# A change to a kernel

A Trainium2 kernel in raw Bass. Each change is traced through the code before it is run; then its result is given, and at the end why.

## The inputs

From the reference program:

~~~python
kernel_name = 'mk_audio_tower_d4_tok_aud1d256_r4_574c9d'
~~~

The reference program's inputs, by name, type and shape:

~~~text
x: float32 [64, 4000]
L0_attn_Wq: float32 [64, 64]
L0_attn_bq: float32 [64]
L0_attn_Wk: float32 [64, 64]
L0_attn_bk: float32 [64]
L0_attn_Wv: float32 [64, 64]
L0_attn_bv: float32 [64]
L0_attn_Wo: float32 [64, 64]
L0_attn_bo: float32 [64]
L0_ffn_Wr: float32 [64, 8]
L0_ffn_br: float32 [8]
L0_ffn_W1: float32 [8, 64, 128]
L0_ffn_b1: float32 [8, 128]
L0_ffn_W2: float32 [8, 128, 64]
L0_ffn_b2: float32 [8, 64]
L0_ffn_gamma: float32 [64]
L0_ffn_beta: float32 [64]
L1_attn_W_Q: float32 [64, 64]
L1_attn_W_K: float32 [64, 64]
L1_attn_W_V: float32 [64, 64]
L1_ffn_ln1_w: float32 [64]
L1_ffn_ln2_w: float32 [64]
L1_ffn_wq: float32 [64, 64]
L1_ffn_wk: float32 [32, 64]
L1_ffn_wv: float32 [32, 64]
L1_ffn_wo: float32 [64, 64]
L1_ffn_router_w: float32 [8, 64]
L1_ffn_w1: float32 [8, 170, 64]
L1_ffn_w2: float32 [8, 64, 170]
L1_ffn_w3: float32 [8, 170, 64]
L2_attn_W_embed: float32 [3, 192, 64]
L2_attn_b_embed: float32 [3, 192]
L2_attn_W_out: float32 [64, 192]
L2_attn_b_out: float32 [64]
L2_ffn_attention_mask: float32 [8, 1, 1, 1024]
L2_ffn_wr: float32 [64, 1]
L2_ffn_br: float32 [1]
L2_ffn_w1: float32 [64, 256]
L2_ffn_b1: float32 [256]
L2_ffn_w2: float32 [256, 64]
L2_ffn_b2: float32 [64]
L3_attn_Wqkv: float32 [64, 1536]
L3_attn_Wout: float32 [512, 64]
L3_attn_bout: float32 [64]
L3_ffn_gate_w: float32 [64, 8]
L3_ffn_gate_b: float32 [8]
L3_ffn_w1: float32 [8, 64, 256]
L3_ffn_b1: float32 [8, 256]
L3_ffn_w2: float32 [8, 256, 64]
L3_ffn_b2: float32 [8, 64]
~~~

## The kernel

This version passes the check below. Parts that the changes do not touch are left out, as marked.

~~~python
import math
from contextlib import ExitStack
import numpy as np
import concourse.bass as bass
from concourse import mybir
F32 = mybir.dt.float32
BF16 = mybir.dt.bfloat16
ALU = mybir.AluOpType
ACT = mybir.ActivationFunctionType
AX = mybir.AxisListType
BATCH, SAMPLES = 64, 4000
C = 64
POINTS = 4 * (SAMPLES - 1) + 1
T = (POINTS - 64) // 64 + 1
PT = 125
OFF = T - PT
ROWS = (OFF, PT)
PAIRS = BATCH // 2
# ... lines 19 to 22 left out
PER = {
# ... lines 24 to 28 left out
    "att0.exp_ready": 8,
    "att0.kept": 2,
    "att0.loaded": 2,
    "att0.m_done": 2,
    "att0.max_ready": 8,
    "att0.mean_stored": 2,
    "att0.qm_ready": 2,
    "att0.s_done": 8,
# ... lines 37 to 53 stand in the diff
    "att2.kept": 6,
    "att2.loaded": 6,
    "att2.stored": 6,
    "att3.exp_ready": 16,
    "att3.kept": 2,
    "att3.loaded": 2,
    "att3.max_ready": 16,
# ... lines 61 to 66 left out
    "att3.s_done": 16,
# ... lines 68 to 123 left out
        self.key = f"{stage}.{name}"
# ... lines 125 to 130 left out
    def one(self):
        self.fired += 1
        return self.sem, self.unit
    def after(self, i, k=None):
        k = self.per - 1 if k is None else k
        return self.sem, (i * self.per + (self.per + k + 2)) * self.unit
# ... lines 137 to 144 left out
        self.key, self.start = f"{stage}.{name}", start
# ... lines 146 to 148 left out
    def one(self, u):
        self.fired += 1
        return self.sems[u], 16
    def after(self, n, u):
        return self.sems[u], (n - u) * (8 * self.per) + 16 * self.per + self.start
    def lagging(self, n, u):
        return self.sems[u], (n - u) * (8 * self.per) + 16
class Stage:
# ... lines 157 to 162 left out
    def __exit__(self, *e):
# ... lines 164 to 168 left out
        sems = [x for s in self.events.values() for x in (s.sems if isinstance(s, TransferEvents) else [s.sem])]
# ... lines 170 to 180 left out
    def sb(self, name, shape, dt=F32):
        return self.ctx.enter_context(self.nc.sbuf_tensor(f"{self.name}_{name}", shape, dt))
# ... lines 183 to 214 left out
class Norm:
    def __init__(self, st, rows, groups, bodies=1, name="norm"):
# ... lines 217 to 225 left out
        self.variance = st.event(name + "_variance", bodies=bodies)
# ... lines 227 to 233 left out
    def scale(self, v, i, k, x, out, eps, chain):
# ... lines 235 to 252 left out
def stage_tokenizer(nc, A, h):
# ... lines 254 to 262 left out
    with Stage(nc, "tok") as st:
# ... lines 264 to 295 left out
        with st.block() as block:
# ... lines 297 to 353 left out
            def _(a):
                a.wait_ge(*memset_done.after(0))
                for s in range(SLOTS):
                    if s < GROUPS:
# ... lines 358 to 364 left out
                        a.activation(gauss[:, u, :], gauss[:, u, :], ACT.Exp, bias=bias[:, 2:3],
                                     scale=-0.5).then_inc(*kernels_done.one())
# ... lines 367 to 439 left out
def pipelined(engine, front, main, steps=None):
    for step in [()] if steps is None else [(s,) for s in range(steps)]:
# ... lines 442 to 448 left out
class HalfNorm:
    def __init__(self, st, bodies, name="norm", rows=PT, groups=4, ways=1, about=True):
# ... lines 451 to 464 left out
        self.variance = st.event(name + "_variance", bodies=bodies)
# ... lines 466 to 496 left out
    def scale(self, g, n, out, way=0):
# ... lines 498 to 500 left out
def waves(engine, parts, steps, period=2):
    depth = len(parts)
    def slot(s, u):
        for step in range(steps):
# ... lines 505 to 517 left out
def since(n, first):
    return not isinstance(n, int) or n >= first
def upto(n):
    return min(n, PAIRS - 1) if isinstance(n, int) else n
# ... lines 522 to 539 left out
    def __init__(self, st, twice=False, tiles=2, rows=PT):
        self.st, self.twice = st, twice
        self.tiles = tiles
        self.F = st.sb("F", [rows, 2, tiles, 2, C])
        self.X = st.sb("X", [rows, 2, tiles, 2, C])
# ... lines 545 to 548 left out
        self.norm = Norm(st, rows, 2 * tiles, bodies=BODIES)
# ... lines 550 to 557 left out
        self.xT_ready = st.event("xT_ready", bodies=BODIES)
# ... lines 559 to 563 left out
    def stream(self, sp, src, dst, beside=None, after=None):
# ... lines 565 to 621 left out
        ins = self.norm.scale(v, n, 0, self.norm.xc[:, :, :], g4(self.xn[:, u, :, :, 0:C]), 1e-5, self.front_vec)
# ... lines 623 to 664 left out
def stage_attention0(nc, A, h, mean_dram):
    H, D = 4, 16
    DV = D + 1
    ROOM = 128 // H
    STEPS = 8
    WAVES = 8
    with Stage(nc, "att0") as st:
        norm = HalfNorm(st, bodies=WAVES)
        tail = HalfNorm(st, bodies=WAVES, name="tail")
        F = st.sb("F", [PT, 2, 2, 2, C])
        X = st.sb("X", [PT, 2, 2, 2, C])
# ... lines 676 to 678 left out
        ident16 = st.sb("ident16", [128, 128], BF16)
# ... lines 680 to 687 left out
        qT = st.sb("qT", [128, 2, 2, T])
        kT = st.sb("kT", [128, 2, 2, T])
        qmT = st.sb("qmT", [128, 2, T])
        V = st.sb("V", [PT, 2, 2, 2 * H, 32])
        M = st.sb("M", [PT, 2, 2, H, 32])
# ... lines 693 to 700 left out
        pS = st.psum("pS", [PT, 4, 512])
# ... lines 702 to 756 left out
                def pre(n, u, step):
                    if step == 3:
                        g.wait_ge(*xn_ready.before(n))
                        norm.center(g, n, g4(F[:, u, :, :, :]))
                def proj(n, u, step):
                    if step == 0:
                        norm.power(g, n)
                        g.wait_ge(*xT_done.before(n))
                        norm.scale(g, n, g4(xn[:, :, :, :])).then_inc(*xn_ready.one())
# ... lines 766 to 813 left out
                def by_query(n, u, s):
                    b, r = s // H, 32 * (s % H)
                    if s == 0:
                        pe.wait_ge(*k_ready.after(n))
                    pe.wait_ge(*max_ready.after(n, s - 2))
                    for t in range(2):
                        ins = pe.matmul(pS[:, 2 + s % 2, t * T:t * T + T], qT[r:r + ROOM, u, b, t * OFF:t * OFF + PT],
                                        kT[r:r + ROOM, u, b, :], start=True, stop=True, tile_position=(r, 0))
                    ins.then_inc(*s_done.one())
# ... lines 823 to 837 left out
                def by_key(n, u, s):
                    b, r = s // H, 32 * ((s + 2) % H)
                    if s % H == 0:
                        pe.wait_ge(*qm_ready.after(n, b))
                    pe.wait_ge(*exp_ready.after(n, s - 2))
                    for t in range(2):
                        ins = pe.matmul(pS[:, s % 2, t * T:t * T + T], kT[r:r + ROOM, u, b, t * OFF:t * OFF + PT],
                                        qmT[r:r + ROOM, b, :], start=True, stop=True, tile_position=(r, 0))
                    ins.then_inc(*st_done.one())
# ... lines 847 to 910 left out
                def pre(n, u, step):
                    if step == 5:
                        norm.square_scalar(a, n)
                def proj(n, u, step):
                    if step == 7:
                        a.wait_ge(*qk_done.after(n))
                        a.activation(qT[:, u, :, :], pQ[:, :, 0:T], ACT.Identity, bias=bqk[:, 0:1])
                        a.activation(kT[:, u, :, :], pQ[:, :, T:2 * T], ACT.Identity, bias=bqk[:, 1:2]).then_inc(
                            *k_ready.one())
# ... lines 920 to 949 left out
                def pre(n, u, step):
                    if step == 3:
                        v.wait_ge(*loaded.after(n, u))
                        norm.sums(v, n, g4(F[:, u, :, :, :]))
                    if step == 7:
                        norm.spread(v, n, 1e-5)
                def proj(n, u, step):
                    if step == 5:
                        v.wait_ge(*xT_done.after(n))
                        v.tensor_scalar(xT[:, u, :], pO[:, 0:T], -10000.0, 10000.0, ALU.max, ALU.min).then_inc(
                            *xT_ready.one())
# ... lines 961 to 1131 left out
def stage_ffn0(nc, A, h, extra, gates, chosen):
    E, F = EXPERTS, 128
    STEPS, PERIOD, WAVES = 4, 8, 16
    with Stage(nc, "ffn0") as st:
        norm = HalfNorm(st, bodies=WAVES)
# ... lines 1137 to 1170 left out
        def nothing(n, u, step):
            pass
        with st.block() as block:
# ... lines 1174 to 1220 left out
            def _(g):
                g.wait_ge(*memset_done.after(0))
                g.wait_ge(*const_loaded.after(0))
                def pre(n, u, step):
                    if step == 1:
                        g.wait_ge(*xn_ready.before(n))
                        norm.center(g, n, g4(Fi[:, u, :, :, :]))
                def proj(n, u, step):
                    if step == 0:
                        norm.power(g, n)
                    if step == 1:
                        if since(n, 4):
                            g.wait_ge(*acc_ready.after(n - 4))
                            g.wait_ge(*xT_done.after(n - 4))
                        norm.scale(g, n, g4(xn[:, u % 4, :, :, :])).then_inc(*xn_ready.one())
# ... lines 1236 to 1245 left out
                def ends(n, u, step):
# ... lines 1247 to 1252 left out
                def last(n, u, step):
# ... lines 1254 to 1262 left out
            def _(pe):
                pe.wait_ge(*const_loaded.after(0))
                def proj(n, u, step):
                    if step == 2:
                        pe.wait_ge(*xn_ready.after(n))
                        pe.wait_ge(*xT_ready.before(n))
                        st.held(pe)
                        for t in range(2):
                            ins = pe.transpose(pX[:, t * OFF:t * OFF + ROWS[t]],
                                               xn[0:ROWS[t], u % 4, t, :, :].rearrange("p b c -> p (b c)"),
                                               ident[0:ROWS[t], 0:ROWS[t]])
                        ins.then_inc(*xT_done.one())
# ... lines 1275 to 1296 left out
                def post(n, u, step):
# ... lines 1298 to 1306 left out
            def _(a):
                def pre(n, u, step):
                    if step == 2:
                        norm.square_scalar(a, n)
                def proj(n, u, step):
                    if step == 3:
                        a.wait_ge(*xT_done.after(n))
                        a.wait_ge(*hid_done.before(n))
                        a.activation(xT[:, :], pX[:, 0:T], ACT.Copy).then_inc(*xT_ready.one())
# ... lines 1316 to 1325 left out
                def post(n, u, step):
# ... lines 1327 to 1331 left out
                def ends(n, u, step):
# ... lines 1333 to 1338 left out
            def _(v):
# ... lines 1340 to 1342 left out
                def pre(n, u, step):
                    if step == 0:
                        v.wait_ge(*loaded.after(n, u % 2))
                        norm.sums(v, n, g4(Fi[:, u, :, :, :]))
                    if step == 3:
                        norm.spread(v, n, 1e-5)
                def proj(n, u, step):
                    if step == 2:
                        if since(n, 2):
                            v.wait_ge(*yT_ready.after(n - 2))
                        v.tensor_copy(own[:, u % 2, :], extra[:, bass.ds(n, 1), :].rearrange(
                            "p o k -> p (o k)")).then_inc(*own_ready.one())
                def post(n, u, step):
# ... lines 1356 to 1365 left out
                def ends(n, u, step):
# ... lines 1367 to 1373 left out
                def last(n, u, step):
# ... lines 1375 to 1389 left out
LOW = T + PT
def stage_retention1(nc, A, h):
    STEPS, WAVES, ROUNDS = 4, 4, 6
    with Stage(nc, "ret1") as st:
        norm = HalfNorm(st, bodies=WAVES)
        F = st.sb("F", [PT, 2, 2, 2, C])
        X = st.sb("X", [PT, 2, 2, 2, C])
# ... lines 1397 to 1405 left out
        V = st.sb("V", [PT, 2, 2, 2, C])
# ... lines 1407 to 1410 left out
        pS = st.psum("pS", [PT, 2, 512])
# ... lines 1412 to 1420 left out
        def nothing(n, u, step):
            pass
        with st.block() as block:
# ... lines 1424 to 1450 left out
            def _(g):
                g.wait_ge(*memset_done.after(0))
                def pre(n, u, step):
                    if step == 0:
                        g.wait_ge(*xn_ready.before(n))
                        norm.center(g, n, g4(F[:, u, :, :, :]))
                        norm.square(g, n)
                    if step == 2:
                        norm.power(g, n)
                    if step == 3:
                        g.wait_ge(*xT_done.before(n))
                        norm.scale(g, n, g4(xn[:, :, :, :])).then_inc(*xn_ready.one())
                def proj(n, u, step):
                    if step == 2:
                        g.wait_ge(*s_done.before(n))
                        for k in range(2):
                            g.wait_ge(*turned.after(n, k))
                            g.tensor_tensor(qkT[:, k, :], turn[:, k, 0, :], turn[:, k, 1, :], ALU.add).then_inc(
                                *qk_ready.one())
                waves(g, (pre, proj, nothing), STEPS)
            @block.tensor
            def _(pe):
# ... lines 1473 to 1498 left out
                def main(n, u, step):
                    if step == 0:
# ... lines 1501 to 1509 left out
                        ins.then_inc(*s_done.one())
# ... lines 1511 to 1523 left out
            def _(a):
                def proj(n, u, step):
                    if step == 0:
                        a.wait_ge(*xT_done.after(n))
                        a.wait_ge(*v_done.before(n))
                        a.activation(xT[:, :], pX[:, 0:T], ACT.Copy).then_inc(*xT_ready.one())
                    if step == 1:
                        a.wait_ge(*v_done.after(n))
                        if since(n, 2):
                            a.wait_ge(*o_done.after(n - 2))
                        a.activation(V[:, u, :, :, :].rearrange("p t b c -> p (t b c)"), pV[:, 0:4 * C],
                                     ACT.Copy).then_inc(*v_ready.one())
                waves(a, (nothing, proj, nothing), STEPS)
            @block.vector
            def _(v):
# ... lines 1539 to 1541 left out
                def pre(n, u, step):
                    if step == 0:
                        v.wait_ge(*loaded.after(n, u))
                        norm.sums(v, n, g4(F[:, u, :, :, :]))
                    if step == 2:
                        norm.spread(v, n, 1e-5)
                def proj(n, u, step):
                    if step == 1:
                        v.wait_ge(*qk_ready.before(n))
                        for k in range(2):
                            v.wait_ge(*r_done.after(n, k))
                            v.tensor_tensor(turn[:, k, :, :], pR[:, k, 0:2 * T].rearrange("c (j t) -> c j t", j=2),
                                            cs[:, :, :], ALU.mult).then_inc(*turned.one())
                def main(n, u, step):
                    if step == 0:
                        v.wait_ge(*s_done.after(n))
                        v.wait_ge(*o_done.before(n))
                        v.tensor_tensor(P[:, :, :], pS[:, :, 0:LOW], bcm(decay[:, :], 1, 2), ALU.mult).then_inc(
# ... lines 1560 to 1568 left out
                waves(v, (pre, proj, main), STEPS)
def stage_attention1(nc, A, h, hx_dram, flatT_dram, mix_dram):
    H, D, KV = 4, 16, 2
    DV = D + 1
    ROOM = 128 // H
    E = EXPERTS
    STEPS, PERIOD, WAVES = 8, 4, 12
    with Stage(nc, "att1") as st:
        norm = HalfNorm(st, bodies=WAVES, ways=2)
        tail = HalfNorm(st, bodies=WAVES, name="tail", about=False)
        F = st.sb("F", [PT, 2, 2, 2, C])
        X = st.sb("X", [PT, 2, 2, 2, C])
        x = st.sb("x", [PT, PERIOD, 2, 2, C])
# ... lines 1582 to 1584 left out
        ident16 = st.sb("ident16", [128, 128], BF16)
        mask = st.sb("mask", [PT, 2, LOW])
        mask16 = st.sb("mask16", [PT, 2, LOW], BF16)
        wqk = st.sb("wqk", [2 * C, 4, 128])
        wv = st.sb("wv", [2 * C, 2 * KV * D])
# ... lines 1590 to 1593 left out
        ones = st.sb("ones", [128, 1])
        xT = st.sb("xT", [2 * C, 2, T])
        turn = st.sb("turn", [128, 2, 2, 2, T])
# ... lines 1597 to 1603 stand in the diff
        rden = st.sb("rden", [PT, 4 * H])
        of = st.sb("of", [PT, 4 * H, D])
        oT = st.sb("oT", [2 * C, T])
# ... lines 1607 to 1620 left out
        pS = st.psum("pS", [PT, 4, 512])
# ... lines 1622 to 1629 left out
        names = """xg_ready x_ready xT_done xT_ready r_done rot_ready q_ready k_ready v_done v_ready s_done max_ready
            m_done qm_ready st_done exp_ready o_done OT_ready turned den_ready of_ready back oT_ready y_done x2_ready
            h_ready fl_ready flT_done flT_ready l_done l_top l_shifted l_exp compared ranked rank_ready vec
            mix_ready mixT_done mixT_ready"""
        (xg_ready, x_ready, xT_done, xT_ready, r_done, rot_ready, q_ready, k_ready, v_done, v_ready, s_done, max_ready,
         m_done, qm_ready, st_done, exp_ready, o_done, OT_ready, turned, den_ready, of_ready, back, oT_ready, y_done,
         x2_ready, h_ready, fl_ready, flT_done, flT_ready, l_done, l_top, l_shifted, l_exp, compared, ranked,
         rank_ready, vec, mix_ready, mixT_done, mixT_ready) = (st.event(y, bodies=WAVES) for y in names.split())
        def nothing(n, u, step):
            pass
        with st.block() as block:
# ... lines 1641 to 1705 left out
            @block.gpsimd
            def _(g):
# ... lines 1708 to 1727 stand in the diff
                def ends(n, u, step):
                    if step == 1:
                        g.wait_ge(*x2_ready.after(n))
# ... lines 1731 to 1741 left out
                def last(n, u, step):
# ... lines 1743 to 1748 left out
                waves(g, (pre, proj, nothing, nothing, nothing, ends, last, nothing), STEPS, PERIOD)
            @block.tensor
            def _(pe):
# ... lines 1752 to 1758 left out
                def project(k, n, u):
                    for j in range(2):
                        for b in range(2):
                            r = slice(b * C, (b + 1) * C)
# ... lines 1763 to 1781 stand in the diff
                        if since(n, 2):
# ... lines 1783 to 1861 stand in the diff
                            pe.wait_ge(*mixT_ready.after(n - 4))
                        st.held(pe)
# ... lines 1864 to 1877 stand in the diff
                        if since(n, 2):
                            pe.wait_ge(*l_shifted.after(n - 2))
                        st.held(pe)
                        for t in range(2):
                            for b in range(2):
                                g = 2 * t + b
# ... lines 1884 to 1894 stand in the diff
                            ins = pe.matmul(pX[0:PT, t * 2 * C:(t + 1) * 2 * C], oT[:, t * OFF:t * OFF + PT], wo[:, :],
                                            start=True, stop=True)
                        ins.then_inc(*y_done.one())
                def ends(n, u, step):
                    if step == 5:
                        pe.wait_ge(*fl_ready.after(n))
                        pe.wait_ge(*flT_ready.before(n))
                        pe.wait_ge(*OT_ready.after(upto(n + 1)))
                        pe.wait_ge(*xT_ready.after(upto(n + 4)))
                        if since(n, 2):
# ... lines 1905 to 1907 left out
                def last(n, u, step):
                    if step == 1:
                        pe.wait_ge(*flT_ready.after(n))
                        pe.wait_ge(*l_shifted.before(n))
                        pe.wait_ge(*x2_ready.after(upto(n + 1)))
# ... lines 1913 to 1917 left out
                def mixed(n, u, step):
                    if step == 3:
                        pe.wait_ge(*mix_ready.after(n))
                        pe.wait_ge(*mixT_ready.before(n))
                        pe.wait_ge(*OT_ready.after(upto(n + 3)))
                        pe.wait_ge(*xT_ready.after(upto(n + 6)))
                        pe.wait_ge(*flT_ready.after(upto(n + 1)))
# ... lines 1925 to 1957 stand in the diff
                    if step == 0:
                        a.wait_ge(*x2_ready.after(n))
                        a.activation(tail.sq[:, :, :], x2[:, :, :], ACT.Square).then_inc(*tail.squared.one())
                    if step == 5:
# ... lines 1962 to 1964 left out
                        a.activation(flT[:, u % 2, :], pO[:, 0:T], ACT.Copy, scale=ln[:, 1:2]).then_inc(
                            *flT_ready.one())
                def last(n, u, step):
                    if step == 2:
                        a.wait_ge(*l_shifted.after(n))
                        a.activation(lg[:, :, :], lg[:, :, :], ACT.Exp).then_inc(*l_exp.one())
                def mixed(n, u, step):
                    if step == 3:
                        a.wait_ge(*mixT_done.after(n))
# ... lines 1974 to 1980 stand in the diff
                v.memset(V[:, :, :, :, :], 0.0).then_inc(*memset_done.one())
                v.memset(tail.expo[:, :], -0.5)
                v.memset(norm.expo[:, :, :], -0.5)
                v.wait_ge(*const_loaded.after(0))
                v.tensor_copy(mask16[:, :, :], mask[:, :, :])
                v.tensor_copy(ident16[:, :], ident[:, :])
                v.wait_ge(*memset_done.after(0, 0))
                v.memset(V[:, :, :, :, D:DV], 1.0).then_inc(*memset_done.one())
                v.wait_ge(*memset_done.after(0))
                def add_max(n, u, b):
                    v.wait_ge(*m_done.after(n, b))
                    v.tensor_tensor(qmT[:, b, :], pQ[:, b, 0:T], qT[:, u % 2, b, :], ALU.add).then_inc(*qm_ready.one())
                def rotate(n, k):
                    v.wait_ge(*r_done.after(n, k))
                    if k == 0:
                        v.wait_ge(*q_ready.before(n))
                        v.tensor_tensor(turn[:, k, 0, :, :], pQ[:, :, 0:T], bcm(cs[:, 0, :], 1, 2), ALU.mult)
                    else:
                        v.wait_ge(*k_ready.before(n))
                        v.scalar_tensor_tensor(turn[:, k, 0, :, :], pQ[:, :, 0:T], ones[:, 0:1],
                                               bcm(cs[:, 0, :], 1, 2), ALU.add, ALU.mult)
# ... lines 2002 to 2030 stand in the diff
                        v.wait_ge(*turned.after(n))
                        o = pX[0:PT, :].rearrange("p (g d) -> p g d", d=32)
                        v.reciprocal(rden[:, :], o[:, :, D]).then_inc(*den_ready.one())
                        v.wait_ge(*den_ready.after(n))
                        v.wait_ge(*back.before(n))
                        v.tensor_tensor(of[:, :, :], o[:, :, 0:D], bc(rden[:, :], D), ALU.mult).then_inc(
                            *of_ready.one())
                    if step == 7:
# ... lines 2039 to 2041 left out
                        v.tensor_tensor(x2[:, :, :], g4(x[:, u, :, :, :]), pX[0:PT, 0:4 * C].rearrange(
                            "p (g c) -> p g c", g=4), ALU.add).then_inc(*x2_ready.one())
                def ends(n, u, step):
                    if step == 1:
                        tail.spread(v, n, 1e-6)
                def last(n, u, step):
# ... lines 2048 to 2050 left out
                    if step == 1:
                        v.wait_ge(*l_done.after(n))
                        pl = pX[0:PT, 0:4 * E].rearrange("p (g e) -> p g e", g=4)
                        v.reduce_max(top[:, :], pl, AX.X).then_inc(*l_top.one())
# ... lines 2055 to 2057 left out
                    if step == 5:
                        v.wait_ge(*l_exp.after(n))
                        v.reduce_sum(total[:, 0, :], lg[:, :, :], AX.X)
# ... lines 2061 to 2064 left out
                        v.reduce_sum(rank[:, :, :], over[:, :, :, :], AX.X).then_inc(*rank_ready.one())
# ... lines 2066 to 2068 left out
                        link(v.reduce_sum(total[:, 1, :], share[:, :, :], AX.X))
# ... lines 2070 to 2075 left out
                waves(v, (pre, proj, front, main, post, ends, last, nothing), STEPS, PERIOD)
# ... lines 2077 to 2091 left out
        self.st = st
# ... lines 2093 to 2117 left out
def stage_experts1(nc, A, h, hx_dram, flatT_dram, mix_dram):
    E, NCH = EXPERTS, 12
    with Stage(nc, "moe1") as st:
# ... lines 2121 to 2127 left out
        X = st.sb("X", [PT, 2, 2, 2, C])
# ... lines 2129 to 2147 left out
        with st.block() as block:
# ... lines 2149 to 2191 left out
            def _(g):
                def front(n, u):
# ... lines 2194 to 2202 left out
            def _(pe):
                pe.wait_ge(*const_loaded.after(0))
                def front(n, u, k):
# ... lines 2206 to 2254 left out
            def _(a):
                def front(n, u, k):
# ... lines 2257 to 2266 left out
            def _(v):
                def front(n, u, k):
# ... lines 2269 to 2282 left out
def stage_attention2(nc, A, h):
    TH, HEADS, W = T // 3, 3, 192
    WC = W // 2
    SCALE = C ** -0.5
    STEPS, WAVES = 4, 6
    GR = 2 * HEADS
    EVEN = TH // 16 * 16
    with Stage(nc, "att2") as st:
        norm = HalfNorm(st, bodies=WAVES, rows=TH, groups=GR)
        F = st.sb("F", [TH, 2, HEADS, 2, C])
        X = st.sb("X", [TH, 2, HEADS, 2, C])
# ... lines 2294 to 2306 left out
        V = st.sb("V", [TH, 2, 2, HEADS * C])
# ... lines 2308 to 2317 left out
        pS = st.psum("pS", [TH, 2, 512])
# ... lines 2319 to 2332 left out
        def nothing(n, u, step):
# ... lines 2334 to 2339 left out
        with st.block() as block:
# ... lines 2341 to 2381 left out
            def _(g):
# ... lines 2383 to 2407 left out
                def ends(n, u, step):
# ... lines 2409 to 2417 left out
            def _(pe):
                pe.wait_ge(*const_loaded.after(0))
                for hd in range(HEADS):
                    for b in range(2):
                        r = slice(b * C, (b + 1) * C)
                        at = slice(hd * C, (hd + 1) * C)
                        for k in range(2):
                            w = we[:, hd, k, :]
                            first, last = k == 0, k == 1
                            pe.matmul(pX[r, at], w, w, start=first, stop=last)
                        for k in range(2):
                            w = we[:, hd, k, :]
                            first, last = k == 0, k == 1
                            pe.matmul(pA[r, at], w, wo[:, k, :], start=first, stop=last)
                        for k in range(2):
                            w = we[:, hd, k, :]
                            first, last = k == 0, k == 1
# ... lines 2435 to 2477 left out
                def ends(n, u, step):
# ... lines 2479 to 2501 left out
                def proj(n, u, step):
                    if step == 0:
                        a.wait_ge(*xT_done.after(n))
                        a.activation(xT[:, u, :], pX[:, 0:T], ACT.Copy).then_inc(*xT_ready.one())
                    if step == 3:
                        a.wait_ge(*v_done.after(n))
                        if since(n, 2):
                            a.wait_ge(*o_done.after(n - 2))
                        a.activation(V[:, u, :, :], pV[:, :, 0:HEADS * C], ACT.Copy).then_inc(*v_ready.one())
# ... lines 2511 to 2524 left out
            def _(v):
# ... lines 2526 to 2541 left out
                def pre(n, u, step):
                    if step == 0:
                        v.wait_ge(*loaded.after(n, u))
                        norm.sums(v, n, g4(F[:, u, :, :, :]))
                    if step == 2:
                        norm.spread(v, n, 1e-5)
                def proj(n, u, step):
                    if step == 1:
                        v.wait_ge(*a_done.after(n))
                        v.tensor_tensor(AT[:, u, :, :], pA[:, 0:T].rearrange("p (n q) -> p n q", n=HEADS),
                                        bc(gb[:, :], TH), ALU.add).then_inc(*a_ready.one())
                def soft(n, u, step):
                    if step == 0:
                        v.wait_ge(*s_done.after(n))
                        v.wait_ge(*exp_ready.before(n))
                        v.tensor_reduce(nb[:, :].rearrange("p (b n) -> p b n", b=2),
                                        pS[:, :, 0:T].rearrange("p b (n k) -> p b n k", n=HEADS), AX.X, ALU.max,
                                        negate=True).then_inc(*max_ready.one())
# ... lines 2560 to 2575 left out
def stage_depths2(nc, A, h):
    F, KEEP = 256, int(0.5 * T) - 1
    STEPS, WAVES, ROUNDS = 4, 4, 6
    with Stage(nc, "mod2") as st:
        norm = HalfNorm(st, bodies=WAVES)
        Fi = st.sb("F", [PT, 2, 2, 2, C])
        X = st.sb("X", [PT, 2, 2, 2, C])
# ... lines 2583 to 2770 left out
                def pre(n, u, step):
                    if step == 0:
                        v.wait_ge(*loaded.after(n, u))
                        norm.sums(v, n, g4(Fi[:, u, :, :, :]))
                    if step == 2:
                        norm.spread(v, n, 1e-5)
# ... lines 2777 to 2804 left out
def stage_attention3(nc, A, h):
    H, D, KNN = 8, 64, 32
    HP = H // 2
    STEPS, PLACES = 2 * HP, 6
    WAVES = 6
# ... lines 2810 to 2812 left out
        norm = HalfNorm(st, bodies=WAVES)
        F = st.sb("F", [PT, 2, 2, 2, C])
        X = st.sb("X", [PT, 2, 2, 2, C])
# ... lines 2816 to 2832 left out
        qT = st.sb("qT", [128, 2, HP, 2, T])
        kT = st.sb("kT", [128, 2, 2, T])
        V = st.sb("V", [PT, 2, 2, 2, H * D])
# ... lines 2836 to 2843 left out
        pS = st.psum("pS", [PT, 4, 512])
# ... lines 2845 to 3061 left out
                def pre(n, u, x):
                    s, place = divmod(x, PLACES)
                    if place == 5 and s == 6:
                        a.wait_ge(*xT_done.after(n))
                        a.activation(xT[:, u, :], pQ[:, 0, 0:T], ACT.Copy).then_inc(*xT_ready.one())
# ... lines 3067 to 3207 left out
def stage_switch3(nc, A, h, mix_dram, out):
    E, F = EXPERTS, 256
    NCH = E * 2
    ROOM = max(1, math.ceil(1.25 * BATCH * T / E))
    BIG = 3.4028234663852886e38
    STEPS, PLACES, PERIOD = E, 5, 4
    WAVES, ROUNDS = 8, 12
    with Stage(nc, "sw3") as st:
        norm = HalfNorm(st, bodies=WAVES)
        Fi = st.sb("F", [PT, 2, 2, 2, C])
        X = st.sb("X", [PT, 2, 2, 2, C])
# ... lines 3219 to 3227 left out
        one = st.sb("one", [1, PT])
        first = st.sb("first", [PT, E])
        upto_f = st.sb("upto", [PT, PT])
# ... lines 3231 to 3500 left out
                def pre(n, u, x):
                    s, place = divmod(x, PLACES)
                    if place == 3 and s == 1:
                        v.wait_ge(*loaded.after(n, u % 2))
                        norm.sums(v, n, g4(Fi[:, u % 2, :, :, :]))
                    if place == 3 and s == 4:
                        norm.spread(v, n, 1e-5)
# ... lines 3508 to 3640 left out
    key = np.arange(PT)[:, None]
# ... lines 3642 to 3766 left out
~~~

## The check

Each version is built for the chip and then run in the instruction-level simulator with its race detector on. The run must end, and the outputs must be finite and agree with the reference within bounds. A version can fail by a data race, a semaphore race, a deadlock, NaN or inf, wrong values, a read of memory that it has not written, or a refusal by the build. The simulator fills memory that was never written with NaN and refuses most reads of bytes that still belong to an earlier tile.

## Change 1, to the kernel above

~~~diff
--- before.py
+++ after.py
@@ -37,17 +37,17 @@
     "att0.st_done": 8,
     "att0.stored": 2,
     "att1.const_loaded": 11,
-    "att1.exp_ready": 8,
+    "att1.exp_ready": 4,
     "att1.kept": 2,
     "att1.loaded": 2,
     "att1.m_done": 2,
-    "att1.max_ready": 8,
+    "att1.max_ready": 4,
     "att1.memset_done": 2,
     "att1.qm_ready": 2,
     "att1.r_done": 2,
     "att1.rot_ready": 2,
-    "att1.s_done": 8,
-    "att1.st_done": 8,
+    "att1.s_done": 4,
+    "att1.st_done": 4,
     "att1.stored": 2,
     "att1.vec": 4,
     "att2.const_loaded": 5,
@@ -1597,7 +1597,7 @@
         qT = st.sb("qT", [128, 2, 2, T])
         kT = st.sb("kT", [128, PERIOD, 2, T])
         qmT = st.sb("qmT", [128, 2, T])
-        V = st.sb("V", [PT, 2, 2, 2 * KV, 32])
+        V = st.sb("V", [PT, PERIOD, 2, 2 * KV, 32])
         M = st.sb("M", [PT, 2, 2, H, 32])
         EX = st.sb("EX", [PT, 2, 2, H, LOW])
         OT = st.sb("OT", [128, 2, T])
@@ -1708,20 +1708,23 @@
                 g.wait_ge(*memset_done.after(0))
                 g.wait_ge(*const_loaded.after(0))
                 def pre(n, u, step):
-                    if step == 3:
+                    if step == 1:
                         g.wait_ge(*x_ready.before(n))
                         norm.center(g, n, g4(F[:, u % 2, :, :, :]))
-                def proj(n, u, step):
-                    if step == 0:
+                    if step == 5:
                         norm.power(g, n)
                         g.wait_ge(*xT_done.before(n))
                         norm.scale(g, n, g4(xg[:, :, :, :]), 1).then_inc(*xg_ready.one())
+                def proj(n, u, step):
+                    if step == 0:
+                        if since(n, PERIOD):
+                            g.wait_ge(*x2_ready.after(n - PERIOD))
                         norm.scale(g, n, g4(x[:, u, :, :, :]), 0).then_inc(*x_ready.one())
-                    if step == 3:
+                    if step == 4:
                         g.wait_ge(*rot_ready.after(n, 0))
                         g.tensor_tensor(qT[:, u % 2, :, :], turn[:, 0, 0, :, :], turn[:, 0, 1, :, :],
                                         ALU.add).then_inc(*q_ready.one())
-                    if step == 5:
+                    if step == 6:
                         g.wait_ge(*rot_ready.after(n, 1))
                         g.tensor_tensor(kT[:, u, :, :], turn[:, 1, 0, :, :], turn[:, 1, 1, :, :],
                                         ALU.add).then_inc(*k_ready.one())
@@ -1763,19 +1766,20 @@
                             ins = pe.matmul(pQ[:, b, j * T:(j + 1) * T], wqk[r, 2 * k + j, :], xT[r, u % 2, :],
                                             start=True, stop=True)
                     ins.then_inc(*r_done.one())
-                def proj(n, u, step):
-                    if step == 1:
+                def pre(n, u, step):
+                    if step == 7:
                         pe.wait_ge(*xg_ready.after(n))
                         pe.wait_ge(*xT_ready.before(n))
-                        if since(n, 3):
-                            pe.wait_ge(*OT_ready.after(n - 3))
+                        if since(n, 4):
+                            pe.wait_ge(*OT_ready.after(n - 4))
                         if since(n, 5):
                             pe.wait_ge(*flT_ready.after(n - 5))
                         if since(n, 7):
                             pe.wait_ge(*mixT_ready.after(n - 7))
                         st.held(pe)
                         turned_rows(pO, xg[:, :, :, :].rearrange("p t b c -> p t (b c)")).then_inc(*xT_done.one())
-                    if step == 2:
+                def proj(n, u, step):
+                    if step == 3:
                         pe.wait_ge(*xT_ready.after(n))
                         if since(n, 1):
                             pe.wait_ge(*v_ready.after(n - 1))
@@ -1783,79 +1787,88 @@
                             pe.wait_ge(*qm_ready.after(n - 2, 1))
                         st.held(pe)
                         project(0, n, u)
-                    if step == 4:
+                    if step == 5:
                         pe.wait_ge(*rot_ready.after(n, 0))
                         st.held(pe)
                         project(1, n, u)
                 def turn_max(n, b):
                     turned_rows(pQ[:, b, :], M[:, :, b, :, :].rearrange("p t h d -> p t (h d)")).then_inc(
                         *m_done.one())
-                def mask_query(n, s):
-                    pe.wait_ge(*max_ready.after(n, s - 2))
-                    pe.matmul(pS[:, 2 + s % 2, 0:LOW], ident16[0:PT, 0:PT], mask16[:, 0, :], start=True, stop=True)
-                def mask_key(n, s):
-                    pe.wait_ge(*exp_ready.after(n, s - 2))
-                    pe.matmul(pS[:, s % 2, 0:LOW], ident16[0:PT, 0:PT], mask16[:, 1, :], start=True, stop=True)
-                def by_query(n, u, s, t):
-                    b, r = s // H, 32 * (s % H)
+                def mask_query(n, d):
+                    pe.wait_ge(*max_ready.after(n, d - 1))
+                    for side in range(2):
+                        pe.matmul(pS[:, 2 + side, 0:LOW], ident16[0:PT, 0:PT], mask16[:, 0, :], start=True, stop=True)
+                def mask_key(n, d):
+                    pe.wait_ge(*exp_ready.after(n, d - 1))
+                    for side in range(2):
+                        pe.matmul(pS[:, side, 0:LOW], ident16[0:PT, 0:PT], mask16[:, 1, :], start=True, stop=True)
+                def by_query(n, u, d, side, t):
+                    b, r = d // 2, 32 * (2 * (d % 2) + side)
                     out, q, k = ((slice(0, PT), slice(0, PT), slice(0, PT)),
                                  (slice(PT, LOW), slice(OFF, T), slice(0, T)))[t]
-                    return pe.matmul(pS[:, 2 + s % 2, out], qT[r:r + ROOM, u % 2, b, q], kT[r:r + ROOM, u, b, k],
+                    return pe.matmul(pS[:, 2 + side, out], qT[r:r + ROOM, u % 2, b, q], kT[r:r + ROOM, u, b, k],
                                      start=False, stop=True, tile_position=(r, 0), skip_group_check=True)
-                def by_key(n, u, s, t):
-                    b, r = s // H, 32 * ((s + 2) % H)
+                def by_key(n, u, d, side, t):
+                    b, r = d // 2, 32 * (2 * (1 - d % 2) + side)
                     out, k, q = ((slice(0, T), slice(0, PT), slice(0, T)),
                                  (slice(T, LOW), slice(OFF, T), slice(OFF, T)))[t]
-                    return pe.matmul(pS[:, s % 2, out], kT[r:r + ROOM, u, b, k], qmT[r:r + ROOM, b, q],
+                    return pe.matmul(pS[:, side, out], kT[r:r + ROOM, u, b, k], qmT[r:r + ROOM, b, q],
                                      start=False, stop=True, tile_position=(r, 0), skip_group_check=True)
                 def front(n, u, step):
                     beside = since(n, 1)
-                    if step == 0:
-                        pe.wait_ge(*q_ready.after(n))
-                        pe.wait_ge(*k_ready.after(n))
-                    mask_query(n, step)
-                    if beside and step % H == 0:
-                        pe.wait_ge(*qm_ready.after(n - 1, step // H))
-                    for t in range(2):
+                    if step % 2 == 0:
+                        d = step // 2
+                        if d == 0:
+                            pe.wait_ge(*q_ready.after(n))
+                            pe.wait_ge(*k_ready.after(n))
+                        mask_query(n, d)
+                        if beside and d % 2 == 0:
+                            pe.wait_ge(*qm_ready.after(n - 1, d // 2))
+                        for t in range(2):
+                            for side in range(2):
+                                if beside:
+                                    key = by_key(n - 1, (u - 1) % PERIOD, d, side, t)
+                                query = by_query(n, u, d, side, t)
                         if beside:
-                            key = by_key(n - 1, (u - 1) % PERIOD, step, t)
-                        query = by_query(n, u, step, t)
-                    if beside:
-                        key.then_inc(*st_done.one())
-                    query.then_inc(*s_done.one())
+                            key.then_inc(*st_done.one())
+                        query.then_inc(*s_done.one())
                     if step == 0:
                         if since(n, 1):
-                            pe.wait_ge(*qm_ready.after(n - 1, 1))
+                            pe.wait_ge(*qm_ready.after(n - 1, 0))
                         pe.wait_ge(*rot_ready.after(n, 1))
                         st.held(pe)
                         for t in range(2):
                             ins = pe.matmul(pQ[0:PT, 0, t * 2 * KV * D:(t + 1) * 2 * KV * D],
                                             xT[:, u % 2, t * OFF:t * OFF + PT], wv[:, :], start=True, stop=True)
                         ins.then_inc(*v_done.one())
-                    if step == 6:
-                        pe.wait_ge(*max_ready.after(n, H - 1))
+                    if step == 7:
+                        pe.wait_ge(*max_ready.after(n, 1))
                         pe.wait_ge(*rot_ready.after(upto(n + 1), 1))
                         pe.wait_ge(*v_ready.after(n))
                         st.held(pe)
                         turn_max(n, 0)
                 def main(n, u, step):
-                    if step == 0:
+                    if step == 1:
                         pe.wait_ge(*max_ready.after(n))
                         pe.wait_ge(*rot_ready.after(upto(n + 1), 1))
                         pe.wait_ge(*v_ready.after(n))
                         st.held(pe)
                         turn_max(n, 1)
-                    mask_key(n, step)
-                    if isinstance(n, int) and n == PAIRS - 1:
-                        if step % H == 0:
-                            pe.wait_ge(*qm_ready.after(n, step // H))
-                        by_key(n, u, step, 0)
-                        by_key(n, u, step, 1).then_inc(*st_done.one())
+                    if step % 2 == 0:
+                        d = step // 2
+                        mask_key(n, d)
+                        if isinstance(n, int) and n == PAIRS - 1:
+                            if d % 2 == 0:
+                                pe.wait_ge(*qm_ready.after(n, d // 2))
+                            for t in range(2):
+                                for side in range(2):
+                                    ins = by_key(n, u, d, side, t)
+                            ins.then_inc(*st_done.one())
                 def post(n, u, step):
-                    if step == 0:
+                    if step == 1:
                         pe.wait_ge(*exp_ready.after(n))
                         pe.wait_ge(*OT_ready.before(n))
-                        pe.wait_ge(*xT_ready.after(upto(n + 2)))
+                        pe.wait_ge(*xT_ready.after(upto(n + 3)))
                         if since(n, 2):
                             pe.wait_ge(*flT_ready.after(n - 2))
                         if since(n, 4):
@@ -1864,14 +1877,14 @@
                         for b in range(2):
                             for hd in range(H):
                                 pe.matmul(pO[32 * hd:32 * hd + 32, b * T:(b + 1) * T],
-                                          V[0:OFF, u % 2, 0, b * KV + hd // 2, :], EX[0:OFF, u % 2, b, hd, 0:T],
+                                          V[0:OFF, u, 0, b * KV + hd // 2, :], EX[0:OFF, u % 2, b, hd, 0:T],
                                           start=True, stop=True)
                             for hd in range(H):
                                 ins = pe.matmul(pO[32 * hd:32 * hd + 32, b * T + OFF:(b + 1) * T],
-                                                V[:, u % 2, 1, b * KV + hd // 2, :], EX[:, u % 2, b, hd, T:LOW],
+                                                V[:, u, 1, b * KV + hd // 2, :], EX[:, u % 2, b, hd, T:LOW],
                                                 start=False, stop=True, skip_group_check=True)
                         ins.then_inc(*o_done.one())
-                    if step == 2:
+                    if step == 3:
                         pe.wait_ge(*OT_ready.after(n))
                         if since(n, 1):
                             pe.wait_ge(*x2_ready.after(n - 1))
@@ -1884,11 +1897,11 @@
                                 ins = pe.transpose(pX[0:PT, g * 128:(g + 1) * 128], OT[:, b, t * OFF:t * OFF + PT],
                                                    ident[:, :])
                         ins.then_inc(*turned.one())
-                    if step == 4:
+                    if step == 5:
                         pe.wait_ge(*of_ready.after(n))
                         st.held(pe)
                         turned_rows(pX, of[:, :, :].rearrange("p (t g) d -> p t (g d)", t=2)).then_inc(*back.one())
-                    if step == 6:
+                    if step == 7:
                         pe.wait_ge(*oT_ready.after(n))
                         st.held(pe)
                         for t in range(2):
@@ -1925,33 +1938,35 @@
                         st.held(pe)
                         turned_rows(pO[0:2 * E, :], mix[:, :, :].rearrange("p (t b) e -> p t (b e)", t=2)).then_inc(
                             *mixT_done.one())
-                waves(pe, (nothing, proj, front, main, post, ends, last, mixed), STEPS, PERIOD)
+                waves(pe, (pre, proj, front, main, post, ends, last, mixed), STEPS, PERIOD)
             @block.scalar
             def _(a):
                 a.wait_ge(*const_loaded.after(0))
                 def pre(n, u, step):
-                    if step == 5:
+                    if step == 3:
                         norm.square_scalar(a, n)
-                def proj(n, u, step):
-                    if step == 1:
+                    if step == 7:
                         a.wait_ge(*xT_done.after(n))
                         a.activation(xT[:, u % 2, :], pO[:, 0:T], ACT.Copy, scale=ln[:, 0:1]).then_inc(*xT_ready.one())
                 def front(n, u, step):
                     if step == 0:
                         a.wait_ge(*v_done.after(n))
-                        a.activation(V[:, u % 2, :, :, 0:D].rearrange("p t g d -> p (t g) d"),
+                        a.activation(V[:, u, :, :, 0:D].rearrange("p t g d -> p (t g) d"),
                                      pQ[0:PT, 0, 0:4 * KV * D].rearrange("p (g d) -> p g d", d=D),
                                      ACT.Copy).then_inc(*v_ready.one())
                 def main(n, u, step):
-                    a.wait_ge(*st_done.after(n, step))
-                    a.activation(EX[:, u % 2, step // H, (step + 2) % H, :], pS[:, step % 2, 0:LOW], ACT.Exp,
-                                 scale=D ** -0.5).then_inc(*exp_ready.one())
+                    if step % 2 == 0:
+                        d = step // 2
+                        hd = 2 * (1 - d % 2)
+                        a.wait_ge(*st_done.after(n, d))
+                        a.activation(EX[:, u % 2, d // 2, hd:hd + 2, :], pS[:, 0:2, 0:LOW], ACT.Exp,
+                                     scale=D ** -0.5).then_inc(*exp_ready.one())
                 def post(n, u, step):
-                    if step == 0:
+                    if step == 1:
                         a.wait_ge(*o_done.after(n))
                         a.activation(OT[:, :, :].rearrange("p b t -> p (b t)"), pO[:, 0:2 * T], ACT.Copy).then_inc(
                             *OT_ready.one())
-                    if step == 4:
+                    if step == 5:
                         a.wait_ge(*back.after(n))
                         a.activation(oT[:, :], pX[:, 0:T], ACT.Copy).then_inc(*oT_ready.one())
                 def ends(n, u, step):
@@ -1974,7 +1989,7 @@
                         a.wait_ge(*mix_stored.lagging(n, u % 2))
                         st.held(a)
                         a.activation(mixT[:, u % 2, :], pO[0:2 * E, 0:T], ACT.Copy).then_inc(*mixT_ready.one())
-                waves(a, (pre, proj, front, main, post, ends, last, mixed), STEPS, PERIOD)
+                waves(a, (pre, nothing, front, main, post, ends, last, mixed), STEPS, PERIOD)
             @block.vector
             def _(v):
                 v.memset(M[:, :, :, :, :], 0.0)
@@ -2002,29 +2017,30 @@
                     v.tensor_tensor(turn[:, k, 1, :, :], pQ[:, :, T:2 * T], bcm(cs[:, 1, :], 1, 2),
                                     ALU.mult).then_inc(*rot_ready.one())
                 def pre(n, u, step):
-                    if step == 3:
+                    if step == 0:
                         v.wait_ge(*loaded.after(n, u % 2))
                         norm.sums(v, n, g4(F[:, u % 2, :, :, :]))
-                    if step == 7:
+                    if step == 4:
                         norm.spread(v, n, 1e-5, (1.0 + 1e-6, 1e-11))
                 def proj(n, u, step):
-                    if step == 2:
+                    if step == 3:
                         rotate(n, 0)
-                    if step == 4:
+                    if step == 5:
                         rotate(n, 1)
                 def front(n, u, step):
-                    b, hd = step // H, step % H
-                    if hd == 0 and since(n, 1):
-                        v.wait_ge(*m_done.after(n - 1, b))
-                    bank = pS[:, 2 + step % 2, :]
-                    v.wait_ge(*s_done.after(n, step))
-                    v.tensor_reduce(M[:, 0, b, hd, D:DV], bank[:, 0:PT], AX.X, ALU.max, negate=True)
-                    v.tensor_reduce(M[:, 1, b, hd, D:DV], bank[:, PT:LOW], AX.X, ALU.max, negate=True).then_inc(
-                        *max_ready.one())
-                    if step == 6:
+                    if step % 2 == 0:
+                        d = step // 2
+                        b, hd = d // 2, 2 * (d % 2)
+                        if hd == 0 and since(n, 1):
+                            v.wait_ge(*m_done.after(n - 1, b))
+                        v.wait_ge(*s_done.after(n, d))
+                        v.tensor_reduce(M[:, 0, b, hd:hd + 2, D], pS[:, 2:4, 0:PT], AX.X, ALU.max, negate=True)
+                        v.tensor_reduce(M[:, 1, b, hd:hd + 2, D], pS[:, 2:4, PT:LOW], AX.X, ALU.max,
+                                        negate=True).then_inc(*max_ready.one())
+                    if step == 7:
                         add_max(n, u, 0)
                 def main(n, u, step):
-                    if step == 0:
+                    if step == 1:
                         add_max(n, u, 1)
                 def post(n, u, step):
                     if step == 3:
~~~

### Trace

1. The hunks in order.
 - PER: att1 `exp_ready`, `max_ready`, `s_done`, `st_done` go from 8 to 4.
 - `V` goes from 2 to `PERIOD` = 4 slots.
 - GpSimd: center moves to pre step 1. Power and the `xg` scale move to pre step 5. The `x` scale stays at proj 0 with a new `x2_ready` wait. `qT` moves to step 4 and `kT` to step 6.
 - PE: the `xT` transpose into `pO` moves from proj 1 to pre 7. The projections move to steps 3 and 5.
 - PE scores: heads go in pairs, keys in banks `pS` 0-1 and queries in 2-3. The V matmul now waits `qm_ready(n-1,0)`. `turn_max` moves to front 7 and main 1.
 - PE post moves to steps 1, 3, 5, 7, reads `V[.., u, ..]` and waits `xT_ready(n+3)`.
 - ScalarE: square at 3, `xT` copy at pre 7, Exp over two banks, post at 1 and 5.
 - VectorE: sums at 0, spread at 4, rotates at 3 and 5, reductions over two banks, `add_max` at front 7 and main 1.

2. Order of parts. Front(n) accumulates onto the mask of main(n-1), so within a step the deeper part must come first; the body of `waves` is left out. In slot s the parts handle pre s, proj s-1, front s-2, main s-3, post s-4, ends s-5, last s-6, mixed s-7.

3. Counts. Front fires `s_done` and `max_ready` at steps 0, 2, 4, 6: 4 each. Main fires `exp_ready` 4 times. `st_done` fires 4 times in front for n-1, and main covers pair 31. `after(0,0)` is per+2 = 6, so the value before any firing has to be 5. `mask_query(0,0)` waits `after(0,-1)` = 0+(4-1+2) = 5, which is met. At n = 1 the same wait is 9, equal to `after(0,3)` = 9. No off-by-one.

4. Is each bank masked and accumulated properly? At d=0 PE writes `start=True` masks to banks 0 and 1, then to 2 and 3. Query side 0 uses row 0 in bank 2, side 1 row 32 in bank 3. Key side 0 uses row 64 in bank 0, side 1 row 96 in bank 1. At d=1 rows swap: query 64/96, key 0/32. The four concurrent row tiles use four banks, as the Trainium skill's PSUM page requires of different row tiles. The t=0 and t=1 outputs split columns 0:125/125:374 and 0:249/249:374, inside the masked 374. Each accumulating matmul finds the bits its own bank's mask set.

5. Are the last-instruction increments enough? The final query and key matmuls carry them. The TensorE page says matmuls complete in program order, so sides 0 and 1 are both finished.

6. Head indices. Query banks 2+side hold head 2(d%2)+side, and `M[:, t, b, hd:hd+2, D]` with hd = 2(d%2) takes them; `[125,2,125]` or `[125,2,249]` reduces to `[125,2]`. Keys hold head 2(1-d%2)+side, matching `EX[.., hd:hd+2, :]`, shape `[125,2,374]` on both sides. Reading PSUM from ScalarE and VectorE is legal, and 374 floats stay inside each bank's 512.

7. Do readers and writers meet in `pS`? `mask_query(n,d)` waits `max_ready(n,d-1)`, covering both query banks. `mask_key(n,d)` waits `exp_ready(n,d-1)`, covering both key banks. The old lag of two became one along with the doubled bank set, so each is drained first.

8. `pQ` bank 0. V of n is now written after only `qm_ready(n-1,0)`. Bank 0 was read by rotate(n,1), covered by `rot_ready(n,1)`, and by `add_max(n-1,0)`, covered by the new wait. `turn_max(n-1,1)` goes to bank 1 at step 1, later. Project(0,n+1) at step 3 waits `v_ready(n)` and `qm_ready(n-1,1)`; the latter comes from VectorE at step 1. `turn_max(n,0)` at step 7 waits `rot_ready(n+1,1)`, fired at step 5. All users are separated.

9. `pO` in slot s. Post(s-4) is at 1, mixed(s-7) at 3, ends(s-5) at 5, pre(s) at 7. Pre waits `OT_ready(s-4)`, `flT_ready(s-5)`, `mixT_ready(s-7)`: exactly these three. Post(s-4) waits `xT_ready(s-1)`, fired in slot s-1 step 7. Ends(s-5) waits `xT_ready(s-1)` and `OT_ready(s-4)`. Mixed(s-7) waits `OT_ready(s-4)`, `xT_ready(s-1)`, `flT_ready(s-6)`. None waits on a later emission; at the end `upto` caps at 31.

10. `xT[:, u%2]`. ScalarE writes pair n at slot n step 7. The last reader of pair n-2 is its V matmul at slot n step 0, and ScalarE waited `v_done(n-2)` there. Closed by that wait.

11. `V` and `EX`. V(n) is written at slot n+2 step 0 and read at slot n+4 step 1. Two slots would let V(n+2), slot n+4 step 0, destroy it. With four, V(n+4) is written in slot n+6, after ScalarE waited `o_done(n)` in slot n+4. `v.memset(V[:, :, :, :, :], 0.0)` and the `D:DV` memset cover all four slots. EX(n+2) starts at slot n+5 step 0, after that same `o_done(n)`. `V` grows 2048 bytes per partition; the total cannot be formed.

12. `M`, `qmT`, `qT`. M for b is rewritten after `m_done(n-1,b)`, waited at d=0 and d=2; `m_done(n-1,1)` is issued at step 1 and consumed at step 4. `turn_max(n,0)` waits `max_ready(n,1)`, i.e. heads 0 to 3 of b=0. `add_max(n,0)` overwrites `qmT[:,0]` after `m_done(n,0)`, which follows the by_key reads of n-1 on PE. `qT[u%2]` is rewritten after `rot_ready(n,0)`, behind project(0,n)'s wait on `qm_ready(n-2,1)`.

13. `x` and the norm. x(n) is written at slot n+1 step 0 after `x2_ready(n-4)`, fired at slot n step 7. The xc scratch is read by `scale(..., 0)` at slot n+1 step 0, and center(n+1) at step 1 waits `x_ready.before`. Power(n+1) is at step 5, after that center. sums(n+1) follows spread(n) on VectorE; by the printed order spread(n) needs the squares of center(n). The waits inside HalfNorm are left out.

14. Is there a cycle? Within a slot the norm chain is sums 0, center 1, square 3, spread 4, power/xg 5, transpose 7, copy 7. Rotation is PE 3, VectorE 3, GpSimd 4, PE 5, VectorE 5, GpSimd 6. Post is o 1, OT 1, turned 3, of 3, back 5, oT 5, y 7, x2 7. On PE step 7 post precedes `turn_max`, which precedes the transpose; VectorE step 7 takes x2 then `add_max`, the same order. Post step 3 waits `l_shifted(n-2)`, whose matmul is at last step 1. No printed wait points at a later step.

15. Loads. VectorE now waits `loaded.after(n)` at step 0 instead of 3. The SyncE block is left out; if it put a same-slot store before that load, a cycle could form. `F` has two slots, and x_ready(n-2) fires in slot n-1 step 0, so buffer space is free by then. Nothing printed shows a cycle.

16. Weighing. The riskiest new access is the V matmul into `pQ` bank 0 on the weaker wait, closed by `qm_ready.after(n - 1, 0)` with `rot_ready.after(n, 1)`. Next is the longer life of `V`, closed by its four slots. What remains lies in the unseen load order and norm waits. The forecast is a pass.

Verdict before the run: it passes the check (chance of passing: 82 in 100).

### Result

The version failed with a data race.

~~~text
RaceCondition: Single-core race (core 0)
WRITE(att1_norm_sum) without proper synchronization with prior op READ(att1_norm_sum) which is DVE instruction #1551, but this WRITE is only synchronized with DVE instructions through #1549.
Prior Instruction I-10477 : DVE TensorScalarPtr out=[dt.float32@att1_norm_var_set+4:[[8, 125], [1, 4]]] in=[dt.float32@att1_norm_sum_set:[[4, 125], [1, 4]], 0.015625015625, 0.00000000001] op0=AluOpType.mult reverse0=False op1=AluOpType.add reverse1=False apply_transpose=False is_tensor_scalar_addr=False is_scalar_tensor_tensor=False is_tensor_tensor_scan=False negate_second_output=False  update:S[att1_norm_variance]++1
Current Instruction I-10479 : DVE TensorReduce wait:S[att1_loaded_1]>=48 out=[dt.float32@att1_norm_sum_set:[[4, 125], [1, 4]]] in=[dt.float32@att1_F_set+256:[[512, 125], [64, 4], [1, 64]]] op=AluOpType.add axis=AxisListType.X  update:S[att1_norm_total]++1
~~~

## Why change 1 failed

Another version passed the same check. Against the failing version:

~~~diff
--- before.py
+++ after.py
@@ -2019,6 +2019,8 @@
                 def pre(n, u, step):
                     if step == 0:
                         v.wait_ge(*loaded.after(n, u % 2))
+                        if since(n, 1):
+                            v.wait_ge(*norm.variance.after(n - 1))
                         norm.sums(v, n, g4(F[:, u % 2, :, :, :]))
                     if step == 4:
                         norm.spread(v, n, 1e-5, (1.0 + 1e-6, 1e-11))
~~~

The message names `att1_norm_sum`. A VectorE op built by `norm.spread` reads it and increments `att1_norm_variance`; the next pair's `norm.sums` then overwrites it with a TensorReduce. The reduce waits only on `att1_loaded_1`, and VectorE's known completions reach #1549, not #1551.

Change 1 moved `norm.sums` from step 3 to 0 and `norm.spread` from 7 to 4. Before it, `rotate(n-1,0)` at step 2 stood between spread(n-1) and sums(n). Its `r_done` wait proved the read finished, through `norm.power` (likely waiting on variance; that body is not printed), `norm.scale`, `xg_ready`, `xT_done`, `xT_ready` and the projection. Now sums(n) runs at step 0 of the slot in which that rotation comes at step 3. For n = 1, slot n-1 has no older pair at all, so no later wait of that slot separates the two.

The deciding rule comes from the message: the checker does not accept VectorE queue order as completion. The repair's `v.wait_ge(*norm.variance.after(n - 1))` waits for the very increment the reader makes, a real ordering that cures the pair. Chip harm is unclear: the VectorE page measures stale same-engine read-after-write, but does not settle a write after a read.

The trace in hindsight. Step 13 went wrong. It says "sums(n+1) follows spread(n) on VectorE" and passes on to the squares of center(n). Issue order was taken as completion order for the shared, single-slot sum buffer. Step 14 then listed "sums 0, center 1, square 3, spread 4" only to look for a cycle, and never asked which wait separates spread(n-1) from the next sums.

The diff itself shows both moves, and the printed `v.wait_ge(*r_done.after(n, k))` in `rotate` shows the lost protection: at old step 2 it preceded sums at step 3, and at new step 3 it follows sums at step 0. Walking pairs 0 and 1 suffices: spread(0) at slot 0 step 4, sums(1) at slot 1 step 0, rotate(0,0) at slot 1 step 3. The only wait printed before `norm.sums` is `loaded`, which concerns the DMA into `F`.

Step 16 named the `pQ` reuse as the riskiest access; neither that nor the longer life of `V` was reported.

To carry over. When a schedule change moves a write of a single-slot scratch buffer, find the wait that proved its last reader had finished, even on the same VectorE queue, and check that this wait still comes before the write for pairs 0 and 1.
